# A change to a kernel

A Trainium2 kernel in raw Bass. Each change is traced through the code before it is run; then its result is given, and at the end why.

## The inputs

From the reference program:

~~~python
kernel_name = 'mk_gnn_resnorm_d4_gnn_r32_1c2ccd'
~~~

The reference program's inputs, by name, type and shape:

~~~text
x: float32 [50000, 64]
src: int32 [50000]
dst: int32 [50000]
edge_type_8: int32 [50000]
edge_weight1: float32 [50000, 1]
L1_gnn_W: float32 [8, 64, 64]
L2_gnn_eW1: float32 [129, 128]
L2_gnn_eb1: float32 [128]
L2_gnn_eW2: float32 [128, 128]
L2_gnn_eb2: float32 [128]
L2_gnn_nW1: float32 [192, 128]
L2_gnn_nb1: float32 [128]
L2_gnn_nW2: float32 [128, 64]
L2_gnn_nb2: float32 [64]
L3_gnn_W1: float32 [64, 64]
L3_gnn_b1: float32 [64]
L3_gnn_W2: float32 [64, 64]
L3_gnn_b2: float32 [64]
L3_gnn_W_emb: float32 [64, 64]
L3_gnn_b_emb: float32 [64]
~~~

## The kernel

This version passes the check below. Parts that the changes do not touch are left out, as marked.

~~~python
import numpy as np
import concourse.bass as bass
from concourse import mybir
# ... lines 4 to 9 stand in the diff
AX = mybir.AxisListType
P = 128
N = 50000
D = 64
HID = 128
REL = 8
QUAD = 4
QUADS = 98
ROUNDS = QUADS // 2
QE = QUAD * P
FULLQ = N // QE
RESTQ = N - FULLQ * QE
T = QUADS * QUAD
NR = P * T
PADKEY = NR - 1
NA = NR + P
CH = 28
CHUNKS = T // CH
CROUNDS = CHUNKS // 2
CW = CH * D
LASTP = P - 1
# ... lines 31 to 36 left out
def bc(ap, shape):
    return ap.to_broadcast(shape)
def flip128(nc, out, a, ident):
    return nc.tensor.matmul(out, a, ident, is_transpose=True, start=True, stop=True)
def clear(nc, sems):
    with nc.Block() as block:
        @block.gpsimd
# ... lines 44 to 52 stand in the diff
    return table[0:NR, :].rearrange("(p t) f -> p (t f)", p=P)[:, bass.ds(c * CW, CW)]
def one_hot(nc, K, high, low, columns, hot_high, hot_low):
    for j in range(QUAD):
# ... lines 56 to 58 left out
def edge_pass(nc, label, K, sources, key, sums, width, kind, zero=(), weights=None, degrees=False):
    ng = len(sources)
    nt = len(sums)
    with ExitStack() as ctx:
        def sb(name, shape, dt=F32):
            return ctx.enter_context(nc.sbuf_tensor(f"{label}_{name}", shape, dt))
        def ps(name, shape):
            return ctx.enter_context(nc.psum_tensor(f"{label}_{name}", shape, F32))
        sems = []
        def sem(name):
            sems.append(K["semaphore"](f"edge_{name}"))
            return sems[-1]
# ... lines 71 to 75 left out
        same = [sb(f"same{h}", [P, QUAD, P]) for h in range(2)]
        sidx = [sb(f"sidx{h}", [P, QUAD], I32) for h in range(2)]
        total = [sb(f"total{h}", [P, QUAD, width]) for h in range(2)]
        earlier = sb("earlier", [P, QUAD])
        scratch = sb("scratch", [P, P])
        away = sb("away", [P, QUAD])
        step = sb("step", [P, QUAD])
# ... lines 83 to 89 left out
        s_same = sem("same")
# ... lines 91 to 96 left out
        s_turn = sem("turn")
# ... lines 98 to 106 left out
        if kind == "mlp":
            s_ew = [sem(f"ew{h}") for h in range(2)]
            s_pt = sem("pt")
# ... lines 110 to 119 left out
            s_b2 = sem("b2")
            p_t = ps("p_t", [P, QE])
            p_1 = ps("p_1", [P, QE])
# ... lines 123 to 126 left out
            s_root = sem("root")
# ... lines 128 to 131 left out
        block = inner.enter_context(nc.Block())
# ... lines 133 to 136 left out
        def _(sp):
# ... lines 138 to 146 left out
            def body(i, first, last):
                for h in range(2):
                    q = i * 2 + h
                    if kind == "mlp":
                        if not first:
                            sp.wait_ge(s_p1, q - 1)
                        load_weights(q, h, RESTQ if last and h == 1 else QE)
                    if zero and h == 1 and not last:
                        if not first:
                            sp.wait_ge(s_sum, q - 2)
                        clear_piece(i)
# ... lines 158 to 184 left out
            def body(i, first, last):
                for h in range(2):
                    q = i * 2 + h
                    scatters = not (first and h == 0)
                    if scatters:
                        pool.wait_ge(s_sidx, q)
                        pool.wait_ge(s_total, q)
                    if not last:
                        pool.wait_ge(s_gidx, q + 3)
                        if kind == "rel":
                            pool.wait_ge(s_z, 4 * q + 4)
                        elif kind == "mlp":
                            pool.wait_ge(s_pt, q + 1)
                        else:
                            pool.wait_ge(s_sum, q + 1)
                        if not scatters:
                            pool.sem_inc(s_turn, 1)
                    for j in range(QUAD):
                        if scatters:
                            scatter_tile(q - 1, 1 - h, j, first and h == 1)
                        if not last:
                            gather_tile(h, j)
# ... lines 207 to 220 left out
            def hand_over(q, h, fresh):
                dve.wait_ge(s_cnt, 7 * q + 7)
                if not fresh:
                    scattered(dve, q)
                nc.vector.tensor_copy(sidx[h][:, :], target[h][:, :]).then_inc(s_sidx, 1)
                if kind == "mlp":
                    dve.wait_ge(s_sum, q + 1)
                    nc.vector.tensor_copy(total[h][:, :, :], p_sum[h][:, :, 0:width]).then_inc(s_total, 1)
# ... lines 229 to 297 left out
                nc.vector.tensor_scalar(K["dinv"][:, :], p_deg[:, 0:T], 1.0, None, ALU.add).then_inc(s_root, 1)
# ... lines 299 to 301 left out
        def _(pe):
            def spread(h):
                for j in range(QUAD):
                    last = nc.tensor.matmul(p_key[h][:, j, :], bc(keys[h][:, j:j + 1], [P, P]),
# ... lines 306 to 309 left out
            def body(i, first, last):
                for h in range(2):
# ... lines 312 to 329 left out
                        nc.tensor.matmul(p_1[:, :], weights["W1"][:, :], ht[:, :], start=True, stop=False)
# ... lines 331 to 343 left out
                    if kind == "rel":
                        def finish(j):
                            pe.wait_ge(s_ztb, 4 * q + j + 1)
                            for c in range(4):
                                mm = nc.tensor.matmul(p_sum[h][:, j, 0:D], ztb[j % 2][:, c, :],
                                                      weights["W"][:, c, :], start=c == 0, stop=c == 3)
                            return mm
                        for j in range(QUAD):
# ... lines 352 to 354 left out
                            for c in range(4):
                                mm = nc.tensor.matmul(
# ... lines 357 to 363 left out
                    else:
                        if degrees:
                            pe.wait_ge(s_hot, q + 1)
                            for j in range(QUAD):
                                mm = nc.tensor.matmul(p_deg[:, 0:T], hot_high[h][:, j, :], hot_low[h][:, j, :],
                                                      start=first and h == 0 and j == 0,
                                                      stop=last and h == 1 and j == QUAD - 1)
                            mm.then_inc(s_deg, 1)
                        message = e2 if kind == "mlp" else rows[h]
                        for j in range(QUAD):
                            mm = nc.tensor.matmul(p_sum[h][:, j, 0:width], same[h][:, j, :],
                                                  message[:, j, :], start=True, stop=True)
                        mm.then_inc(s_sum, 1)
            rounds(pe, ROUNDS, body)
        @block.scalar
        def _(act):
            def hand_over(q, h, fresh):
                act.wait_ge(s_sum, q + 1)
                if not fresh:
                    scattered(act, q)
                nc.scalar.copy(total[h][:, :, :], p_sum[h][:, :, 0:width]).then_inc(s_total, 1)
# ... lines 385 to 390 stand in the diff
                            nc.scalar.copy(ztb[j % 2][:, :, :], p_zt[j % 2][:, :, :]).then_inc(s_ztb, 1)
                    if kind == "mlp":
                        act.wait_ge(s_pt, q + 1)
                        if not (first and h == 0):
                            act.wait_ge(s_p1, q)
                        nc.scalar.copy(ht[:, :], p_t[:, :]).then_inc(s_ht, 1)
# ... lines 397 to 399 left out
                        nc.scalar.activation(e1[:, :], p_1[:, :], ACT.Silu,
                                             bias=weights["b1"][:, 0:1]).then_inc(s_e1, 1)
                        act.wait_ge(s_b2, q + 1)
# ... lines 403 to 410 stand in the diff
            if degrees:
                act.wait_ge(s_root, 1)
                nc.scalar.activation(K["dinv"][:, :], K["dinv"][:, :], ACT.Sqrt).then_inc(s_root, 1)
        inner.close()
        clear(nc, sems)
def prepare(nc, K, src, dst, rel, x, xp, y0, sums):
    with ExitStack() as ctx:
        def sb(name, shape, dt=F32):
            return ctx.enter_context(nc.sbuf_tensor(f"pre_{name}", shape, dt))
        sems = []
        def sem(name):
            sems.append(ctx.enter_context(nc.semaphore(f"pre_{name}")))
            return sems[-1]
        lists = (("src", src, PADKEY), ("dst", dst, PADKEY), ("rel", rel, 0))
        raw = [sb(f"raw_{n}", [QUADS, QE], I32) for n, _, _ in lists]
        rawf = [sb(f"rawf_{n}", [QUADS, QE]) for n, _, _ in lists]
# ... lines 427 to 432 left out
        sparei = sb("sparei", [P, 1], I32)
        hot_high = [sb(f"hot_high{h}", [P, QUAD, P], F16) for h in range(2)]
# ... lines 435 to 440 stand in the diff
        s_raw = sem("raw")
        s_x = sem("x")
        s_xp = sem("xp")
        s_y = sem("y")
        s_y0 = sem("y0")
# ... lines 446 to 452 stand in the diff
        s_v = sem("v")
        s_hot = sem("hot")
        s_deg = sem("deg")
        s_max = sem("max")
        s_root = sem("root")
        inner = ctx.enter_context(ExitStack())
        block = inner.enter_context(nc.Block())
        @block.gpsimd
        def _(pool):
            nc.gpsimd.memset(K["ident"][:, :], 0.0).then_inc(s_const, 1)
            nc.gpsimd.memset(K["before"][:, :], 1.0).then_inc(s_const, 1)
            pool.wait_ge(s_const, 2)
            nc.gpsimd.affine_select(out=K["ident"][:, :], in_=K["ident"][:, :],
                                    compare_op=ALU.not_equal, fill=1.0, base=0, pattern=[[-1, P]],
                                    channel_multiplier=1).then_inc(s_const, 1)
            nc.gpsimd.affine_select(out=K["before"][:, :], in_=K["before"][:, :],
                                    compare_op=ALU.is_gt, fill=0.0, base=0, pattern=[[-1, P]],
                                    channel_multiplier=1).then_inc(s_const, 1)
            nc.gpsimd.iota(iotai[:, :], [[1, T]], base=0, channel_multiplier=0).then_inc(s_const, 1)
            nc.gpsimd.iota(sparei[:, :], [[1, 1]], base=NR, channel_multiplier=1).then_inc(s_const, 1)
        @block.sync
        def _(sp):
# ... lines 475 to 481 left out
            for a in range(0, T * D, XW):
                for p0, p1 in ((0, 112), (112, LASTP)):
                    sp.dma_start(rows[p0:p1, a:a + XW], full[p0:p1, a:a + XW]).then_inc(s_x, 16)
            sp.dma_start(rows[LASTP:P, 0:LASTT * D],
                         x[LASTP * T:N, :].rearrange("(a n) f -> a (n f)", a=1)).then_inc(s_x, 16)
            sp.wait_ge(s_x, 16 * (2 * XPARTS + 1))
            to = xp.rearrange("(p t) f -> p (t f)", p=P)
            for n in range(XPARTS):
                sp.dma_start(to[:, n * XW:(n + 1) * XW], rows[:, n * XW:(n + 1) * XW]).then_inc(s_xp, 16)
            sp.wait_ge(s_zero, 1)
            for table in sums:
                flat = table.rearrange("(p t) f -> p (t f)", p=P)
                for a in range(0, flat.shape[1], PIECE):
                    sp.dma_start(flat[:, a:a + PIECE], K["zero"][:, :]).then_inc(s_clear, 16)
            to = y0.rearrange("(p t) f -> p (t f)", p=P)
            for n in range(XPARTS):
                sp.wait_ge(s_y, n + 1)
                sp.dma_start(to[:, n * XW:(n + 1) * XW], rows[:, n * XW:(n + 1) * XW]).then_inc(s_y0, 16)
            sp.wait_ge(s_y0, 16 * XPARTS)
# ... lines 501 to 506 stand in the diff
            nc.vector.memset(K["zero"][:, :], 0.0).then_inc(s_zero, 1)
            nc.vector.memset(K["eps"][:, :], EPS)
# ... lines 509 to 516 left out
            for n, name in enumerate(("src", "dst", "rel")):
                dve.wait_ge(s_pt, n + 1)
# ... lines 519 to 543 left out
            def body(i, first, last):
                for h in range(2):
                    q = i * 2 + h
                    if not first:
                        dve.wait_ge(s_deg, q - 1)
                    one_hot(nc, K, high[0], low[0], bass.ds(q, 1), hot_high[h], hot_low[h]).then_inc(s_hot, 1)
            rounds(dve, ROUNDS, body)
# ... lines 551 to 554 left out
            nc.vector.reciprocal(K["dis"][:, :], K["dis"][:, :]).then_inc(s_v, 1)
            dve.wait_ge(s_v, v + 2)
            nc.vector.tensor_tensor(K["dis"][:, :], K["dis"][:, :], present[:, :], ALU.mult).then_inc(s_v, 1)
            dve.wait_ge(s_v, v + 3)
            dve.wait_ge(s_xp, 16 * XPARTS)
            for n in range(XPARTS):
# ... lines 561 to 572 stand in the diff
            for n in range(3):
                pe.wait_ge(s_rawf, n + 1)
                for j in range(QUAD):
                    mm = flip128(nc, p_t[n][:, j, 0:QUADS], rawf[n][:, j * P:(j + 1) * P],
                                             K["ident"][0:QUADS, 0:QUADS])
                mm.then_inc(s_pt, 1)
            def body(i, first, last):
                for h in range(2):
                    q = i * 2 + h
                    pe.wait_ge(s_hot, q + 1)
                    for j in range(QUAD):
                        mm = nc.tensor.matmul(p_deg[:, 0:T], hot_high[h][:, j, :], hot_low[h][:, j, :],
                                              start=first and h == 0 and j == 0,
                                              stop=last and h == 1 and j == QUAD - 1)
                    mm.then_inc(s_deg, 1)
# ... lines 588 to 593 stand in the diff
            nc.scalar.activation(K["dis"][:, :], K["dis"][:, :], ACT.Sqrt).then_inc(s_root, 1)
        inner.close()
        clear(nc, sems)
def node_pass(nc, label, K, kind, ins, outs, weights=None, copy=None):
# ... lines 598 to 604 stand in the diff
        def sb(name, shape, dt=F32):
            return ctx.enter_context(nc.sbuf_tensor(f"{label}_{name}", shape, dt))
        def ps(name, shape):
            return ctx.enter_context(nc.psum_tensor(f"{label}_{name}", shape, F32))
        sems = []
        def sem(name):
# ... lines 611 to 621 stand in the diff
        s_done = sem("done")
        s_v = sem("v")
        s_w = sem("w")
        s_value = sem("value")
        s_c = sem("c")
        s_sq = sem("sq")
# ... lines 628 to 641 stand in the diff
            s_p = sem("p")
# ... lines 643 to 664 stand in the diff
                for n in of:
                    w = widths[n]
                    sp.dma_start(got[n][h][:, :, :].rearrange("p t f -> p (t f)"),
                                 ins[n][0:NR, :].rearrange("(p t) f -> p (t f)", p=P)[:, bass.ds(c * (CH * w), CH * w)]
                                 ).then_inc(signal[h], 16)
            def store(c, h):
                sp.wait_ge(s_done, c + 1)
                for n, table in enumerate(outs):
                    of = result[n][h][:, :, :].rearrange("p t f -> p (t f)")
                    if kind != "conv2":
                        sp.dma_start(chunk_of(table, c), of).then_inc(s_out[h], 16)
                        continue
                    full, tail = table
                    to = full[0:LASTP * T, :].rearrange("(p t) f -> p (t f)", p=LASTP)
                    sp.dma_start(to[0:112, bass.ds(c * CW, CW)], of[0:112, :]).then_inc(s_out[h], 16)
                    sp.dma_start(to[112:LASTP, bass.ds(c * CW, CW)], of[112:LASTP, :]).then_inc(s_out[h], 16)
                    sp.dma_start(tail.rearrange("(a t) f -> a (t f)", a=1)[:, bass.ds(c * CW, CW)],
                                 of[LASTP:P, :]).then_inc(s_out[h], 16)
                if copy is not None:
                    sp.dma_start(chunk_of(copy, c), of).then_inc(s_out[h], 16)
            load(0, 0, range(early), s_in)
            load(0, 0, range(early, len(ins)), s_late)
            if copy is not None:
                sp.dma_start(copy[NR:NA, :], K["zero"][:, 0:D]).then_inc(s_tail, 16)
            def body(i, first, last):
                for h in range(2):
                    c = i * 2 + h
# ... lines 692 to 698 stand in the diff
                                sp.wait_ge(s_value, c)
# ... lines 700 to 706 stand in the diff
            rounds(sp, CROUNDS, body)
            store(CHUNKS - 1, 1)
            for h in range(2):
                sp.wait_ge(s_out[h], 16 * stores * CROUNDS)
            if copy is not None:
                sp.wait_ge(s_tail, 16)
            if kind == "conv2":
                full, tail = outs[0]
                sp.dma_start(full[LASTP * T:N, :].rearrange("(a n) f -> a (n f)", a=8),
                             tail[0:LASTT, :].rearrange("(a n) f -> a (n f)", a=8)).then_inc(s_tail, 16)
                sp.wait_ge(s_tail, 16)
        @block.vector
        def _(dve):
            def scale_of(name, c):
                return bc(K[name][:, bass.ds(c * CH, CH)].unsqueeze(2), [P, CH, D])
# ... lines 722 to 728 stand in the diff
                if kind == "norm0":
                    v = value[h][:, :, :]
                    nc.vector.tensor_tensor(v, g[1], g[2], ALU.add).then_inc(s_v, 1)
                    dve.wait_ge(s_v, 2 * c + 1)
                    nc.vector.tensor_tensor(v, v, scale_of("dis", c), ALU.mult).then_inc(s_v, 1)
                    dve.wait_ge(s_v, 2 * c + 2)
                    nc.vector.tensor_tensor(v, v, g[0], ALU.add).then_inc(s_value, 1)
# ... lines 736 to 803 stand in the diff
                                     bias=K["eps"][:, 0:1]).then_inc(s_std, 1)
            def to_sbuf(i, k, first):
                m, c, h, b, n = place(i, k)
# ... lines 807 to 827 stand in the diff
                    m, c, h, b, n = place(i, k)
                    if not (last and k == NS - 1):
                        to_sbuf(i, k + 1, first)
                    if kind == "mlp":
                        act.wait_ge(s_p, m + 1)
                        if not (first and k < 2):
# ... lines 834 to 854 stand in the diff
                return
            def flip(i, k, first):
                m, c, h, b, n = place(i, k)
                if n == 0:
# ... lines 859 to 878 stand in the diff
                pe.wait_ge(s_t, m + 1)
# ... lines 880 to 904 stand in the diff
                    if not (last and k == NS - 1):
                        flip(i, k + 1, first)
                    if kind == "mlp":
                        first_product(i, k, first)
                        if not (first and k == 0):
# ... lines 910 to 916 stand in the diff
                second_product(CROUNDS - 1, NS - 1, False)
        inner.close()
        clear(nc, sems)
def gnn(nc, x, src, dst, rel, ew, W, eW1, eb1, eW2, eb2, nW1, nb1, nW2, nb2, W1, b1, W2, b2, We, be, out):
# ... lines 921 to 926 left out
    x3 = table("x3")
    y3 = table("y3")
    y4 = table("y4")
    tail = table("out_tail", T)
# ... lines 931 to 933 left out
    sums3 = [table(f"sums3_{n}", NA) for n in range(2)]
    sums4 = [table(f"sums4_{n}", NA) for n in range(2)]
    with ExitStack() as ctx:
        def sb(name, shape, dt=F32):
            return ctx.enter_context(nc.sbuf_tensor(name, shape, dt))
        K = {name: sb(name, shape) for name, shape in (
            ("ident", [P, P]), ("before", [P, P]), ("iota", [P, T]), ("spare", [P, 1]), ("eps", [P, 1]),
            ("src", [P, QUAD, QUADS]), ("dst", [P, QUAD, QUADS]),
            ("rel", [P, QUAD, QUADS]), ("dis", [P, T]), ("dinv", [P, T]), ("zero", [P, PIECE]))}
# ... lines 943 to 954 left out
        we1 = sb("we1", [P, HID])
        we1d = sb("we1d", [1, HID])
# ... lines 957 to 982 stand in the diff
        node_pass(nc, "n1", K, "norm0", [xp] + sums0, [x1], copy=sums1[0])
        edge_pass(nc, "e1", K, [(x1, K["srci"])], K["dst"], sums1, D, "rel", zero=sums2, weights={"W": wrel})
        node_pass(nc, "n2", K, "norm", sums1, [x2])
        edge_pass(nc, "e2", K, [(x2, K["srci"]), (x2, K["dsti"])], K["src"], sums2, HID, "mlp",
# ... lines 987 to 997 stand in the diff
def kernel(**inputs):
    import numpy as _np
# ... lines 1000 to 1014 left out
~~~

## The check

Each version is built for the chip and then run in the instruction-level simulator with its race detector on. The run must end, and the outputs must be finite and agree with the reference within bounds. A version can fail by a data race, a semaphore race, a deadlock, NaN or inf, wrong values, a read of memory that it has not written, or a refusal by the build. The simulator fills memory that was never written with NaN and refuses most reads of bytes that still belong to an earlier tile. The race detector takes semaphore waits and drains, with what follows from them, as order. Queue order serves between TensorE's matmuls and transposes, except in the row-tile case below; on another engine it does not order a compute instruction's write after an earlier compute instruction's read, whatever the distance. It also counts as data races, when nothing orders them, two engines on one PSUM bank and 32-partition quadrant, reads included; two matmuls from different row tiles of one tiling mode into one bank and quadrant; and two Pool instructions in which different Q7 cores both read or both write the same 16 partitions, the cores being counted from each operand's start partition. A wait on an engine's compute instruction covers its earlier compute instructions. Most reads of SBUF or PSUM bytes last written under another tensor's name are refused, padding included.

## Change 1, to the kernel above

~~~diff
--- before.py
+++ after.py
@@ -4,6 +4,7 @@
 from contextlib import ExitStack
 F32 = mybir.dt.float32
 F16 = mybir.dt.float16
+BF16 = mybir.dt.bfloat16
 I32 = mybir.dt.int32
 ALU = mybir.AluOpType
 ACT = mybir.ActivationFunctionType
@@ -44,9 +45,10 @@
         def _(pool):
             for s in sems:
                 pool.sem_clear(s)
-def rounds(eng, count, body):
-    body(0, True, False)
-    with eng.Fori(1, count - 1) as i:
+def rounds(eng, count, body, alone=1):
+    for i in range(alone):
+        body(i, i == 0, False)
+    with eng.Fori(alone, count - 1) as i:
         body(i, False, False)
     body(count - 1, False, True)
 def chunk_of(table, c):
@@ -385,6 +387,8 @@
             def body(i, first, last):
                 for h in range(2):
                     q = i * 2 + h
+                    if kind != "mlp" and not (first and h == 0):
+                        hand_over(q - 1, 1 - h, first)
                     if kind == "rel":
                         for j in range(QUAD):
                             act.wait_ge(s_zt, 4 * q + j + 1)
@@ -403,8 +407,6 @@
                         if not (first and h == 0):
                             act.wait_ge(s_sum, q)
                         nc.scalar.activation(e2[:, :, :], biased[:, :, :], ACT.Silu).then_inc(s_e2, 1)
-                    if kind != "mlp" and not (first and h == 0):
-                        hand_over(q - 1, 1 - h, first)
             rounds(act, ROUNDS, body)
             if kind != "mlp":
                 hand_over(QUADS - 1, 1, False)
@@ -435,6 +437,8 @@
         hot_low = [sb(f"hot_low{h}", [P, QUAD, T], F16) for h in range(2)]
         xall = sb("xall", [P, T, D])
         present = sb("present", [P, T])
+        part16 = sb("part16", [3, D], BF16)
+        kept = sb("kept", [3, D])
         p_t = [ctx.enter_context(nc.psum_tensor(f"pre_p_t{k}", [P, QUAD, P], F32)) for k in range(3)]
         p_deg = ctx.enter_context(nc.psum_tensor("pre_p_deg", [P, 512], F32))
         s_padded = sem("padded")
@@ -446,7 +450,8 @@
         s_zero = sem("zero")
         s_clear = sem("clear")
         s_weights = sem("weights")
-        s_inc = sem("inc")
+        s_bias = sem("bias")
+        s_blank = sem("blank")
         s_const = sem("const")
         s_rawf = sem("rawf")
         s_pt = sem("pt")
@@ -501,6 +506,8 @@
             sp.wait_ge(s_clear, 16 * len(sums) * (NA * D // P // PIECE))
         @block.vector
         def _(dve):
+            for weights in K["diagonal"]:
+                nc.vector.memset(weights, 0.0).then_inc(s_blank, 1)
             for n, (_, _, pad) in enumerate(lists):
                 nc.vector.memset(raw[n][:, :], pad).then_inc(s_padded, 1)
             nc.vector.memset(xall[96:P, LASTT:T, :], 0.0).then_inc(s_padded, 1)
@@ -561,12 +568,31 @@
                 part = xall[:, n * XC:(n + 1) * XC, :]
                 nc.vector.tensor_tensor(part, part, bc(K["dis"][:, n * XC:(n + 1) * XC].unsqueeze(2), [P, XC, D]),
                                         ALU.mult).then_inc(s_y, 1)
-            resn, rese, inc = K["residuals"]
-            nc.vector.tensor_copy(resn[0:D, :], K["ident"][0:D, 0:D])
-            nc.vector.tensor_copy(inc[0:D, :], K["ident"][0:D, 0:D]).then_inc(s_inc, 1)
-            dve.wait_ge(s_inc, 1)
+            w2e, biases = K["residual"], K["biases"]
             dve.wait_ge(s_weights, 16 * len(K["loads"]))
-            nc.vector.tensor_tensor(rese[:, :], rese[:, :], inc[:, :], ALU.add)
+            nc.vector.tensor_tensor(w2e[D:P, :], w2e[D:P, :], K["ident"][D:P, D:P], ALU.add)
+            nc.vector.memset(K["ones3"][:, :], 1.0)
+            b = 0
+            def step(op):
+                nonlocal b
+                op.then_inc(s_bias, 1)
+                b += 1
+                dve.wait_ge(s_bias, b)
+            for parts, to in biases:
+                if len(parts) > 1:
+                    step(nc.vector.tensor_tensor(parts[0][:, :], parts[0][:, :], parts[1][:, :], ALU.add))
+                rest = parts[0]
+                for r in range(3):
+                    step(nc.vector.tensor_copy(part16[:, :], rest[:, :]))
+                    if r < 2:
+                        step(nc.vector.tensor_tensor(rest[:, :], rest[:, :], part16[:, :], ALU.subtract))
+                    if r == 0:
+                        step(nc.vector.tensor_scalar(kept[:, :], part16[:, :], K["ident"][0:3, 0:1], None, ALU.mult))
+                    else:
+                        step(nc.vector.scalar_tensor_tensor(out=kept[:, :], in0=part16[:, :],
+                                                            scalar=K["ident"][0:3, r:r + 1], in1=kept[:, :],
+                                                            op0=ALU.mult, op1=ALU.add))
+                step(nc.vector.tensor_copy(to[:, :, :], bc(kept[:, :].unsqueeze(1), [3, QUAD, D])))
         @block.tensor
         def _(pe):
             pe.wait_ge(s_const, 6)
@@ -588,6 +614,7 @@
             rounds(pe, ROUNDS, body)
         @block.scalar
         def _(act):
+            act.wait_ge(s_blank, 2)
             for to, of in K["loads"]:
                 act.dma_start(to, of).then_inc(s_weights, 16)
             act.wait_ge(s_max, 1)
@@ -598,7 +625,6 @@
     dense = kind in ("mlp", "conv1", "conv2")
     conv = kind in ("conv1", "conv2")
     normed = kind != "conv1"
-    wide = kind in ("mlp", "conv2")
     NQ = CH // QUAD
     NS = 2 * NQ
     with ExitStack() as ctx:
@@ -611,11 +637,14 @@
             sems.append(K["semaphore"](f"node_{name}"))
             return sems[-1]
         widths = [t.shape[1] for t in ins]
+        late = 1 if kind == "conv2" else 0
+        early = len(ins) - late
         got = [[sb(f"in{n}_{h}", [P, CH, w]) for h in range(2)] for n, w in enumerate(widths)]
         result = [[sb(f"out{n}_{h}", [P, CH, D]) for h in range(2)] for n in range(len(outs))]
         value = [sb(f"value{h}", [P, CH, D]) for h in range(2)]
         s_in = [sem(f"in{h}") for h in range(2)]
         s_late = [sem(f"late{h}") for h in range(2)]
+        s_beside = sem("beside")
         s_out = [sem(f"out{h}") for h in range(2)]
         s_turn = sem("turn")
         s_tail = sem("tail")
@@ -628,14 +657,13 @@
         s_var = sem("var")
         s_std = sem("std")
         s_x3 = sem("x3")
-        cent = sb("cent", [P, CH, D])
+        cent = [sb(f"cent{h}", [P, CH, D]) for h in range(2)]
         sq = sb("sq", [P, CH, D])
         mean = sb("mean", [P, CH])
         var = sb("var", [P, CH])
         std = sb("std", [P, CH])
-        rstd = sb("rstd", [P, CH])
+        rstd = [sb(f"rstd{h}", [P, CH]) for h in range(2)]
         if dense:
-            s_ones = sem("ones")
             s_z = sem("z")
             s_pt = sem("pt")
             s_t = sem("t")
@@ -643,22 +671,23 @@
             s_u = sem("u")
             s_q = sem("q")
             s_o = sem("o")
-            z = [sb(f"z{h}", [P, CH, D]) for h in range(2)] if conv else None
-            flat_a = [sb(f"flat_a{n}", [P, QE]) for n in range(NQ)] if wide else None
-            flat_x = [sb(f"flat_x{n}", [D + 1, QE]) for n in range(NQ)]
-            p_a = [ps(f"p_a{b}", [P, QE]) for b in range(2)] if wide else None
-            p_x = [ps(f"p_x{b}", [P, QE]) for b in range(2)]
-            p_o = [ps(f"p_o{b}", [P, QUAD, P]) for b in range(2)]
+            zx = [sb(f"zx{h}", [P, CH, P if kind == "conv2" else D]) for h in range(2)] if conv else None
+            XQ = QE if kind == "conv2" else QE // 2
+            flat_x = [sb(f"flat_x{n}", [P, XQ]) for n in range(NQ)]
+            p_x = [ps(f"p_x{b}", [P, 512]) for b in range(2)]
+            p_o = [ps(f"p_o{b}", [P, 2 * QUAD, D]) for b in range(2)]
             if kind == "mlp":
+                flat_a = [sb(f"flat_a{n}", [P, QE]) for n in range(NQ)]
                 u = [sb(f"u{b}", [P, QE]) for b in range(2)]
+                p_a = [ps(f"p_a{b}", [P, QE]) for b in range(2)]
                 p_1 = [ps(f"p_1{b}", [P, QE]) for b in range(2)]
         inner = ctx.enter_context(ExitStack())
         block = inner.enter_context(nc.Block())
         stores = 3 if kind == "conv2" else len(outs) + (copy is not None)
-        late = 1 if kind == "conv2" else 0
-        early = len(ins) - late
         def place(i, k):
             return i * NS + k, i * 2 + k // NQ, (k // NQ) % 2, k % 2, k % NQ
+        def slot(j):
+            return slice((j % 2 * 2 + j // 2) * P, (j % 2 * 2 + j // 2 + 1) * P)
         @block.sync
         def _(sp):
             def load(c, h, of, signal):
@@ -692,7 +721,7 @@
                     if not (last and h == 1):
                         if not (first and h == 0):
                             if kind == "mlp":
-                                sp.wait_ge(s_pt, c * NQ)
+                                sp.wait_ge(s_o, c * NQ)
                             elif conv:
                                 sp.wait_ge(s_z, c)
                             else:
@@ -700,7 +729,7 @@
                         load(c + 1, 1 - h, range(early), s_in)
                         if late:
                             if not (first and h == 0):
-                                sp.wait_ge(s_pt, c * NQ)
+                                sp.wait_ge(s_beside, c)
                             load(c + 1, 1 - h, range(early, len(ins)), s_late)
                     if not (first and h == 0):
                         store(c - 1, 1 - h)
@@ -722,7 +751,7 @@
             def before(i, k, first):
                 c = i * 2 + k
                 h = k % 2
-                g = [got[n][h][:, :, :] for n in range(len(ins))]
+                g = [got[n][h][:, :, :] for n in range(early)]
                 if kind == "mlp":
                     return
                 dve.wait_ge(s_in[h], 16 * early * (i + k // 2 + 1))
@@ -736,68 +765,132 @@
                 elif kind == "norm":
                     nc.vector.tensor_tensor(value[h][:, :, :], g[0], g[1], ALU.add).then_inc(s_value, 1)
                 else:
-                    if not (first and k < 2):
+                    if k >= 2:
                         dve.wait_ge(s_pt, (c - 1) * NQ)
-                    v = z[h][:, :, :]
+                    v = zx[h][:, :, 0:D]
                     nc.vector.tensor_tensor(v, g[0], g[1], ALU.add).then_inc(s_v, 1)
                     dve.wait_ge(s_v, c + 1)
                     nc.vector.tensor_tensor(v, v, scale_of("dinv", c), ALU.mult).then_inc(s_z, 1)
-            def center(i, h):
-                c = i * 2 + h
-                if dense:
-                    dve.wait_ge(s_o, (c + 1) * NQ)
-                else:
-                    dve.wait_ge(s_value, c + 1)
+            def means(c, h):
                 nc.vector.tensor_reduce(mean[:, :], value[h][:, :, :], AX.X, ALU.add).then_inc(s_w, 1)
                 dve.wait_ge(s_w, 3 * c + 1)
                 nc.vector.tensor_scalar(mean[:, :], mean[:, :], 1.0 / D, None, ALU.mult).then_inc(s_w, 1)
+            def center(c, h, first):
                 dve.wait_ge(s_w, 3 * c + 2)
-                nc.vector.tensor_tensor(cent[:, :, :], value[h][:, :, :],
+                if not dense and not first:
+                    dve.wait_ge(s_done, c - 1)
+                nc.vector.tensor_tensor(cent[h][:, :, :], value[h][:, :, :],
                                         bc(mean[:, :].unsqueeze(2), [P, CH, D]), ALU.subtract).then_inc(s_c, 1)
-            def norm(i, h, first):
-                c = i * 2 + h
+            def variance(c):
                 dve.wait_ge(s_sq, c + 1)
                 nc.vector.tensor_reduce(var[:, :], sq[:, :, :], AX.X, ALU.add).then_inc(s_var, 1)
+            def scale(c, h):
                 dve.wait_ge(s_std, c + 1)
-                nc.vector.reciprocal(rstd[:, :], std[:, :]).then_inc(s_w, 1)
+                nc.vector.reciprocal(rstd[h][:, :], std[:, :]).then_inc(s_w, 1)
+            def norm(c, h, written):
                 dve.wait_ge(s_w, 3 * c + 3)
-                if not first:
-                    dve.wait_ge(s_out[h], 16 * stores * i)
-                op = nc.vector.tensor_tensor(result[0][h][:, :, :], cent[:, :, :],
-                                             bc(rstd[:, :].unsqueeze(2), [P, CH, D]), ALU.mult)
+                if written is not None:
+                    dve.wait_ge(s_out[h], 16 * stores * written)
+                op = nc.vector.tensor_tensor(result[0][h][:, :, :], cent[h][:, :, :],
+                                             bc(rstd[h][:, :].unsqueeze(2), [P, CH, D]), ALU.mult)
+                op.then_inc(s_x3 if kind == "mlp" else s_done, 1)
+            def scaled(c, h):
+                dve.wait_ge(s_x3, c + 1)
+                nc.vector.tensor_tensor(result[1][h][:, :, :], result[0][h][:, :, :],
+                                        scale_of("dinv", c), ALU.mult).then_inc(s_done, 1)
+            def out_of(i, k, first):
+                m, c, h, b, n = place(i, k)
+                part = slice(n * QUAD, (n + 1) * QUAD)
+                if n == 0:
+                    dve.wait_ge(s_in[h], 16 * early * (i + 1))
+                    if not first:
+                        dve.wait_ge(s_c, c - 1)
+                dve.wait_ge(s_q, m + 1)
+                nc.vector.tensor_tensor(value[h][:, part, :], p_o[b][:, 0:QUAD, :], got[0][h][:, part, :],
+                                        ALU.add).then_inc(s_o, 1)
+            def finish(c, h, n, written):
+                if n == 0:
+                    dve.wait_ge(s_o, (c + 1) * NQ)
+                    means(c, h)
+                if n == 1:
+                    center(c, h, True)
+                if n == 3:
+                    variance(c)
+                if n == 5:
+                    scale(c, h)
+                    norm(c, h, written)
+                if n == 6:
+                    scaled(c, h)
+            def body(i, first, last):
                 if kind == "mlp":
-                    op.then_inc(s_x3, 1)
-                    dve.wait_ge(s_x3, c + 1)
-                    op = nc.vector.tensor_tensor(result[1][h][:, :, :], result[0][h][:, :, :],
-                                                 scale_of("dinv", c), ALU.mult)
-                op.then_inc(s_done, 1)
-            if dense:
-                for n in range(NQ):
-                    op = nc.vector.memset(flat_x[n][D:D + 1, :], 1.0)
-                op.then_inc(s_ones, 1)
-            def body(i, first, last):
+                    for k in range(NS):
+                        m, c, h, b, n = place(i, k)
+                        out_of(i, k, first)
+                        if h == 1:
+                            finish(c - 1, 0, n, None if first else i)
+                        elif not first:
+                            finish(c - 1, 1, n, i - 1 if type(i) is not int or i > 1 else None)
+                    return
                 for h in range(2):
                     c = i * 2 + h
-                    if conv and not (last and h == 1):
-                        before(i, h + 1, first)
-                    if normed:
-                        center(i, h)
-                        if not dense and not (last and h == 1):
-                            before(i, h + 1, first)
-                        norm(i, h, first)
-                    else:
+                    if not normed:
+                        if not last:
+                            before(i, h + 2, first)
                         dve.wait_ge(s_o, (c + 1) * NQ)
                         if not first:
                             dve.wait_ge(s_out[h], 16 * stores * i)
                         nc.vector.tensor_tensor(result[0][h][:, :, :], value[h][:, :, :],
                                                 scale_of("dinv", c), ALU.mult).then_inc(s_done, 1)
+                        continue
+                    if dense:
+                        dve.wait_ge(s_o, (c + 1) * NQ)
+                    else:
+                        dve.wait_ge(s_value, c + 1)
+                    means(c, h)
+                    center(c, h, first)
+                    if dense and not last:
+                        before(i, h + 2, first)
+                    if not dense and not (last and h == 1):
+                        before(i, h + 1, first)
+                    variance(c)
+                    scale(c, h)
+                    if dense:
+                        norm(c, h, None if first else i)
             before(0, 0, True)
-            rounds(dve, CROUNDS, body)
+            if conv:
+                before(0, 1, True)
+            rounds(dve, CROUNDS, body, alone=2 if kind == "mlp" else 1)
+            if kind == "mlp":
+                for n in range(NQ):
+                    finish(CHUNKS - 1, 1, n, CROUNDS - 1)
+        @block.gpsimd
+        def _(pool):
+            if dense and not late:
+                return
+            def body(i, first, last):
+                for h in range(2):
+                    c = i * 2 + h
+                    if late:
+                        pool.wait_ge(s_late[h], 16 * (i + 1))
+                        if not first:
+                            pool.wait_ge(s_pt, (c - 1) * NQ)
+                        pool.sem_inc(s_turn, 1)
+                        nc.gpsimd.tensor_copy(zx[h][:, :, D:P], got[early][h][:, :, :]).then_inc(s_beside, 1)
+                        continue
+                    pool.wait_ge(s_w, 3 * c + 3)
+                    pool.wait_ge(s_c, c + 1)
+                    if not first:
+                        pool.wait_ge(s_out[h], 16 * stores * i)
+                    pool.sem_inc(s_turn, 1)
+                    nc.gpsimd.tensor_tensor(result[0][h][:, :, :], cent[h][:, :, :],
+                                            bc(rstd[h][:, :].unsqueeze(2), [P, CH, D]), ALU.mult
+                                            ).then_inc(s_done, 1)
+            rounds(pool, CROUNDS, body)
         @block.scalar
         def _(act):
-            def square(c):
+            def square(c, h):
                 act.wait_ge(s_c, c + 1)
-                nc.scalar.activation(sq[:, :, :], cent[:, :, :], ACT.Square).then_inc(s_sq, 1)
+                nc.scalar.activation(sq[:, :, :], cent[h][:, :, :], ACT.Square).then_inc(s_sq, 1)
             def root(c):
                 act.wait_ge(s_var, c + 1)
                 nc.scalar.activation(std[:, :], var[:, :], ACT.Sqrt, scale=1.0 / D,
@@ -807,21 +900,20 @@
                 act.wait_ge(s_pt, m + 1)
                 if not (first and k < NQ):
                     act.wait_ge(s_q, m + 1 - NQ)
-                if wide:
-                    w = D if kind == "conv2" else P
-                    nc.scalar.copy(flat_a[n][0:w, :], p_a[b][0:w, :])
-                nc.scalar.copy(flat_x[n][0:D, :], p_x[b][0:D, :]).then_inc(s_t, 1)
+                if kind == "mlp":
+                    nc.scalar.copy(flat_a[n][:, :], p_a[b][:, :])
+                nc.scalar.copy(flat_x[n][:, :], p_x[b][:, 0:XQ]).then_inc(s_t, 1)
             def out_of(i, k, first):
                 m, c, h, b, n = place(i, k)
                 act.wait_ge(s_q, m + 1)
                 if n == 0 and not (first and k < NS):
                     act.wait_ge(s_c if normed else s_done, c - 1)
-                nc.scalar.activation(value[h][:, n * QUAD:(n + 1) * QUAD, :], p_o[b][:, :, 0:D],
+                nc.scalar.activation(value[h][:, n * QUAD:(n + 1) * QUAD, :], p_o[b][:, 0:QUAD, :],
                                      ACT.Relu if kind == "conv1" else ACT.Copy).then_inc(s_o, 1)
             def body(i, first, last):
                 if not dense:
                     for h in range(2):
-                        square(i * 2 + h)
+                        square(i * 2 + h, h)
                         root(i * 2 + h)
                     return
                 for k in range(NS):
@@ -834,21 +926,21 @@
                             act.wait_ge(s_q, m - 1)
                         nc.scalar.activation(u[b][:, :], p_1[b][:, :], ACT.Silu,
                                              bias=weights["b1"][:, 0:1]).then_inc(s_u, 1)
-                    if not (first and k == 0):
+                    if conv and not (first and k == 0):
                         out_of(i, k - 1, first)
                     if normed and not (first and h == 0):
-                        if n == 3:
-                            square(c - 1)
-                        if n == 5:
+                        if n == 2:
+                            square(c - 1, 1 - h)
+                        if n == 4:
                             root(c - 1)
             if dense:
                 to_sbuf(0, 0, True)
             rounds(act, CROUNDS, body)
-            if dense:
+            if conv:
                 out_of(CROUNDS - 1, NS - 1, False)
-                if normed:
-                    square(CHUNKS - 1)
-                    root(CHUNKS - 1)
+            if dense and normed:
+                square(CHUNKS - 1, 1)
+                root(CHUNKS - 1)
         @block.tensor
         def _(pe):
             if not dense:
@@ -859,20 +951,23 @@
                     if kind == "mlp":
                         pe.wait_ge(s_in[h], 16 * early * (i + k // NS + 1))
                     if late:
-                        pe.wait_ge(s_late[h], 16 * late * (i + k // NS + 1))
+                        pe.wait_ge(s_beside, c + 1)
                     if conv:
                         pe.wait_ge(s_z, c + 1)
                 if not (first and k < 2):
                     pe.wait_ge(s_t, m - 1)
                 pe.sem_inc(s_turn, 1)
-                x_of = {"mlp": got[0], "conv1": z, "conv2": got[-1]}[kind]
-                a_of = {"mlp": got[-1], "conv1": None, "conv2": z}[kind]
-                for j in range(QUAD):
+                for j in range(0, QUAD, 1 if kind == "conv2" else 2):
                     t = n * QUAD + j
-                    if wide:
-                        w = D if kind == "conv2" else P
-                        flip128(nc, p_a[b][0:w, j * P:(j + 1) * P], a_of[h][:, t, :], K["ident"][:, :])
-                    mm = flip128(nc, p_x[b][0:D, j * P:(j + 1) * P], x_of[h][:, t, :], K["ident"][:, :])
+                    if kind == "conv2":
+                        of, at = zx[h][:, t, :], j
+                    elif kind == "conv1":
+                        of, at = zx[h][:, t:t + 2, :].rearrange("p t f -> p (t f)"), j // 2
+                    else:
+                        of, at = got[0][h][:, t:t + 2, :].rearrange("p t f -> p (t f)"), j // 2
+                        for jj in (j, j + 1):
+                            flip128(nc, p_a[b][:, slot(jj)], got[1][h][:, n * QUAD + jj, :], K["ident"][:, :])
+                    mm = flip128(nc, p_x[b][:, at * P:(at + 1) * P], of, K["ident"][:, :])
                 mm.then_inc(s_pt, 1)
             def first_product(i, k, first):
                 m, c, h, b, n = place(i, k)
@@ -880,25 +975,28 @@
                 if not (first and k < 2):
                     pe.wait_ge(s_u, m - 1)
                 nc.tensor.matmul(p_1[b][:, :], weights["Wa"][:, :], flat_a[n][:, :], start=True, stop=False)
-                nc.tensor.matmul(p_1[b][:, :], weights["Wx"][:, :], flat_x[n][0:D, :], start=False,
-                                 stop=True).then_inc(s_p, 1)
+                for e in range(2):
+                    mm = nc.tensor.matmul(p_1[b][:, e * 2 * P:(e + 1) * 2 * P],
+                                          weights["Wx"][:, e, :], flat_x[n][:, :],
+                                          start=False, stop=e == 1)
+                mm.then_inc(s_p, 1)
             def second_product(i, k, first):
                 m, c, h, b, n = place(i, k)
-                pe.wait_ge(s_t, m + 1)
-                if kind == "mlp":
-                    pe.wait_ge(s_u, m + 1)
+                pe.wait_ge(s_u if kind == "mlp" else s_t, m + 1)
                 if not (first and k < 2):
                     pe.wait_ge(s_o, m - 1)
-                for j in range(QUAD):
-                    part = slice(j * P, (j + 1) * P)
-                    mm = nc.tensor.matmul(p_o[b][:, j, 0:D], flat_x[n][0:D + 1, part],
-                                          weights["res"][0:D + 1, :], start=True, stop=not wide)
-                    if kind == "mlp":
-                        mm = nc.tensor.matmul(p_o[b][:, j, 0:D], u[b][:, part], weights["W2"][:, :],
-                                              start=False, stop=True)
-                    elif kind == "conv2":
-                        mm = nc.tensor.matmul(p_o[b][:, j, 0:D], flat_a[n][0:D, part], weights["W2"][0:D, :],
-                                              start=False, stop=True)
+                nc.tensor.matmul(p_o[b][:, 0:QUAD, :], K["ones3"][:, :], weights["b"][:, :, :],
+                                 start=True, stop=False)
+                if kind == "conv1":
+                    for j in range(0, QUAD, 2):
+                        mm = nc.tensor.matmul(p_o[b][:, j:j + 2, :], flat_x[n][:, j // 2 * P:(j // 2 + 1) * P],
+                                              weights["W"][:, :], start=False, stop=j == QUAD - 2)
+                else:
+                    of = u[b] if kind == "mlp" else flat_x[n]
+                    for j in range(QUAD):
+                        part = slot(j) if kind == "mlp" else slice(j * P, (j + 1) * P)
+                        mm = nc.tensor.matmul(p_o[b][:, j, :], of[:, part], weights["W"][:, :],
+                                              start=False, stop=j == QUAD - 1)
                 mm.then_inc(s_q, 1)
             def body(i, first, last):
                 for k in range(NS):
@@ -910,7 +1008,6 @@
                             second_product(i, k - 1, first)
                     else:
                         second_product(i, k, first)
-            pe.wait_ge(s_ones, 1)
             flip(0, 0, True)
             rounds(pe, CROUNDS, body)
             if kind == "mlp":
@@ -957,26 +1054,28 @@
         we2 = sb("we2", [P, HID])
         be1 = sb("be1", [P, 1])
         be2 = sb("be2", [P, HID])
-        wnx = sb("wnx", [D, HID])
+        wnx = sb("wnx", [P, 2, HID])
         wna = sb("wna", [HID, HID])
         wn2 = sb("wn2", [HID, D])
         bn1 = sb("bn1", [P, 1])
-        w1b = sb("w1b", [D + 1, D])
-        w2 = sb("w2", [D, D])
-        resn = sb("resn", [D + 1, D])
-        rese = sb("rese", [D + 1, D])
-        inc = sb("inc", [D + 1, D])
-        K["residuals"] = (resn, rese, inc)
-        def row(a):
-            return a.rearrange("(a n) -> a n", a=1)
+        w1 = sb("w1", [P, 2 * D])
+        w2e = sb("w2e", [P, D])
+        bias = {name: sb(f"bias_{name}", [3, D]) for name in ("n2", "1", "2", "emb")}
+        bias16 = {name: sb(f"bias16_{name}", [3, QUAD, D], BF16) for name in ("n2", "1", "2")}
+        K["ones3"] = sb("ones3", [3, P], BF16)
+        K["diagonal"] = (w1[:, :], wnx[:, :, :])
+        K["residual"] = w2e
+        K["biases"] = (((bias["n2"],), bias16["n2"]), ((bias["1"],), bias16["1"]),
+                       ((bias["2"], bias["emb"]), bias16["2"]))
         def column(a):
             return a.rearrange("(n a) -> n a", a=1)
         loads = ((wrel[:, :, :], W.rearrange("(c r) i h -> (r i) c h", r=2)), (we1[:, :], eW1[0:2 * D, :]),
                  (we1d[:, :], eW1[2 * D:2 * D + 1, :]), (we2[:, :], eW2), (be1[:, :], column(eb1)),
-                 (be2[:, :], eb2.partition_broadcast(P)), (wnx[:, :], nW1[0:D, :]), (wna[:, :], nW1[D:D + HID, :]),
-                 (wn2[:, :], nW2), (bn1[:, :], column(nb1)), (w1b[0:D, :], W1), (w1b[D:D + 1, :], row(b1)),
-                 (w2[:, :], W2), (resn[D:D + 1, :], row(nb2)), (rese[0:D, :], We), (rese[D:D + 1, :], row(b2)),
-                 (inc[D:D + 1, :], row(be)))
+                 (be2[:, :], eb2.partition_broadcast(P)), (wnx[0:D, 0, :], nW1[0:D, :]), (wnx[D:P, 1, :], nW1[0:D, :]),
+                 (wna[:, :], nW1[D:D + HID, :]), (wn2[:, :], nW2), (bn1[:, :], column(nb1)),
+                 (w1[0:D, 0:D], W1), (w1[D:P, D:P], W1), (w2e[0:D, :], W2), (w2e[D:P, :], We),
+                 (bias["n2"][:, :], nb2.partition_broadcast(3)), (bias["1"][:, :], b1.partition_broadcast(3)),
+                 (bias["2"][:, :], b2.partition_broadcast(3)), (bias["emb"][:, :], be.partition_broadcast(3)))
         K["loads"] = loads
         prepare(nc, K, src, dst, rel, x, xp, y0, sums0)
         edge_pass(nc, "e0", K, [(y0, K["dsti"])], K["src"], sums0, D, "plain", zero=sums1[1:], degrees=True)
@@ -987,11 +1086,11 @@
                   zero=sums3[1:],
                   weights={"W1": we1, "w1d": we1d, "W2": we2, "b1": be1, "b2": be2, "ew": ew})
         node_pass(nc, "n3", K, "mlp", [x2] + sums2, [x3, y3], copy=sums3[0],
-                  weights={"Wx": wnx, "Wa": wna, "W2": wn2, "b1": bn1, "res": resn})
+                  weights={"Wx": wnx, "Wa": wna, "b1": bn1, "W": wn2, "b": bias16["n2"]})
         edge_pass(nc, "e3", K, [(y3, K["srci"])], K["dst"], sums3, D, "plain", zero=sums4[1:])
-        node_pass(nc, "n4", K, "conv1", sums3, [y4], copy=sums4[0], weights={"res": w1b})
+        node_pass(nc, "n4", K, "conv1", sums3, [y4], copy=sums4[0], weights={"W": w1, "b": bias16["1"]})
         edge_pass(nc, "e4", K, [(y4, K["srci"])], K["dst"], sums4, D, "plain")
-        node_pass(nc, "n5", K, "conv2", sums4 + [x3], [(out, tail)], weights={"W2": w2, "res": rese})
+        node_pass(nc, "n5", K, "conv2", sums4 + [x3], [(out, tail)], weights={"W": w2e, "b": bias16["2"]})
 _INS = ["x", "src", "dst", "edge_type_8", "edge_weight1", "L1_gnn_W", "L2_gnn_eW1", "L2_gnn_eb1",
         "L2_gnn_eW2", "L2_gnn_eb2", "L2_gnn_nW1", "L2_gnn_nb1", "L2_gnn_nW2", "L2_gnn_nb2",
         "L3_gnn_W1", "L3_gnn_b1", "L3_gnn_W2", "L3_gnn_b2", "L3_gnn_W_emb", "L3_gnn_b_emb"]
~~~

### Trace

1. Hunks in order.
   - `BF16` and `rounds(..., alone=1)` are added.
   - Edge pass: the ScalarE `hand_over(q - 1)` moves ahead of the `ztb` copies.
   - `prepare`: adds `part16`, `kept`, `s_bias`, `s_blank`, memsets of `w1`/`wnx`, and the bias split into three bf16 rows.
   - `node_pass`: doubles `cent` and `rstd`, adds `s_beside`, `zx` and `slot`, and changes the shapes of `p_o` and `flat_x`.
   - VectorE is rescheduled (`finish`, `out_of`, `before` two ahead). A GpSimd block appears. ScalarE squares at n=2 and roots at n=4.
   - TensorE transposes in pairs, uses split `Wx` and adds the bias by a K=3 product.
   - `gnn`: new weights, loads and bias tables.

2. Constants: T=392, CH=28, CHUNKS=14, CROUNDS=7, NQ=7, NS=14. With `alone=2` VectorE runs i=0,1, a loop over 2..5, then 6. The other engines run 0, 1..5, 6. Every engine covers all 14 chunks.

3. Edge move, kind "rel": can `hand_over(q-1)` block the copies it now precedes? It needs `s_sum` >= q, from the products of q-1, whose `ztb` copies came in the previous trip. The scatter it depends on is of an earlier quad, in a Pool trip gated by earlier `s_z`. The body of `scattered` is not printed, but no printed wait there needs `ztb` of q. For "plain" nothing lay between the two positions.

4. `prepare`: do the zero fills race the loads into `w1` and `wnx`? Two memsets increment `s_blank`, and ScalarE does `act.wait_ge(s_blank, 2)` before its first `dma_start`. VectorE waits 16*len(loads) before touching `w2e` or a bias. `ident` reaches VectorE through `s_const` 6, TensorE and `s_pt`. `w2e[D:P]` and `ident[D:P, D:P]` both start at partition 64, so quadrants match.

5. Bias split: r=0 stores bf16(rest), subtracts it, and keeps it on row 0 by `ident[0:3, 0:1]`. r=1 and r=2 add rows 1 and 2. Each op is followed by its own `s_bias` wait, so rewriting `part16` follows its reads. The rows of `kept` are exact bf16 values; a product with three ones sums them. The embedding bias is added first for "2".

6. PSUM: `p_o` is 8*64*4 = 2048 bytes, one bank; "mlp" uses 2 each of `p_x`, `p_o`, `p_a`, `p_1`, all 8. The bias product has `start=True` over columns 0..255 and later products have `start=False`. The Trainium skill's PSUM page says a set bit accumulates, so all four quarters add onto the bias. `p_1` is likewise opened over all 512 columns by `Wa`. The K=3 operands start at partition 0, as do the K=128 ones, so no different row tile of one mode appears.

7. Layout, "mlp": pair (0,1) goes to `flat_x` columns 0..127 and (2,3) to 128..255, even rows 0..63, odd rows 64..127. `Wx[:, 0]` is nonzero on the low half, giving tokens 0,2 in columns 0..255; `Wx[:, 1]` gives 1,3 in 256..511. `slot` maps 0,1,2,3 to blocks 0,2,1,3, which agrees. The residual is now `got[0]`, added by VectorE. "conv1" uses block-diagonal `w1`; its output [P,2,64] and moving [P,128] both have 128 elements. "conv2" stacks z over x3 against W2 over We+I.

8. "mlp" input reuse: `load(c+1)` waits `s_o` >= 7c. For c=1 that is 7, so chunk 0 has been added by VectorE and its transposes precede `s_q`. `got[0]` and `got[1]` are both free.

9. "mlp" results: finish(0) at i=0 needs no store. At i=1,h=0 finish(1) passes None. At i=2,h=0 finish(3) waits for 1 store on half 1 (chunk 1). At i=1,h=1 finish(2) waits for 1 on half 0. The tail finish(13) waits for 6: chunks 1,3,...,11. All three stores are counted by `stores`.

10. Does "mlp" cycle? ScalarE at n=2 waits `s_c`, from `center` after `out_of` n=1. That needs `second_product` 1, run in TensorE step 2 behind flip 3 and `first_product` 2; those need `to_sbuf` 1 and 2 and silu 0, all done. ScalarE at n=4 needs `variance` after `out_of` 3, which needs silu 3 and `to_sbuf` 4, again done. At the chunk end flip needs `load(c+1)`, released by `s_o` 7c and the preceding store's `s_done` c-1. No loop closes.

11. Write after read on VectorE. `mean` for c+1 follows `variance(c)`, which waits `s_sq`, and the square waited for `s_c`. In "mlp" `value[h]` waits `s_c` c-1. `cent[h]`, `rstd[h]` in "conv2": norm(c-2) lacks its own wait, but later `s_w` waits are on later VectorE instructions and so cover it. In "mlp" `scaled` waits `s_x3`. `std` is rewritten only after `s_var` of a later `variance`, behind the reciprocal.

12. Norm on GpSimd (n1, n2): it waits `s_w` 3c+3, `s_c` c+1 and the stores of its half. VectorE rewrites `cent[h]` only after `s_done` >= c-1: for c=2, value 1, chunk 0. `rstd[h]` follows. Operands are SBUF only and start at partition 0, so each Q7 core keeps its partitions.

13. "conv2": GpSimd copies x3 into `zx[h][:, :, D:P]` after `s_late` and, past the first round, `s_pt` >= 7(c-1); VectorE writes columns 0..63 under the same bound. TensorE waits both `s_beside` c+1 and `s_z` c+1. SP reloads after `s_beside` c.

14. `before` two ahead: chunk c+2 needs `load(c+2)` in SP trip c+1, behind store(c-1), which needs `s_done` c, already given. `s_in` counts i+2 for k=2,3 fit. At the last round no call is made. `s_turn` now has two incrementing engines in "conv2", but no printed line waits on it.

15. Space: "mlp" trades 7168 bytes of `flat_x` for `cent`, and "conv2" grows by about 7 KiB to 136 KiB of large tiles. `PIECE` is not printed, so the total cannot be formed; the growth is small.

16. Forecast: no fault follows from the printed lines. The riskiest new access is the rewrite of `cent[h]` while GpSimd may still read it, closed by `dve.wait_ge(s_done, c - 1)`. Residual doubt lies in the builder's view of the mixed matmul shapes and in unprinted edge lines. A pass is expected.

Verdict before the run: it passes the check (chance of passing: 79 in 100).

### Result

The version passed the check.

## Why change 1 passed

A near version failed with a data race:

~~~text
PsumBankConflict: PSUM bank conflict (core 0): PE WRITE(n3_p_10) and the earlier PE WRITE(n3_p_10) both use PSUM bank 6, partitions 0-31, and nothing orders them: the earlier instruction is PE instruction #6886 and engine PE is only synchronized with PE instructions through #6878. PSUM collision: two Tensor Engine matmuls from different row tiles (stationary operands at SBUF partitions 0 and 64, tiling mode 64x128) write the same PSUM bank quadrant (partitions 0-127 and 0-127) without ordering. The PE array runs different row tiles of one tiling mode concurrently; on trn2 this is NRT error 1004 (PSUM_COLLISION) at 4 or more fp32 columns per matmul and silently wrong sums at 1-2 columns.
[cut]
~~~

From that version to this one:

~~~diff
--- before.py
+++ after.py
@@ -507,5 +507,6 @@
         @block.vector
         def _(dve):
-            nc.vector.memset(K["diagonal"][:, :], 0.0).then_inc(s_blank, 1)
+            for weights in K["diagonal"]:
+                nc.vector.memset(weights, 0.0).then_inc(s_blank, 1)
             for n, (_, _, pad) in enumerate(lists):
                 nc.vector.memset(raw[n][:, :], pad).then_inc(s_padded, 1)
@@ -614,5 +615,5 @@
         @block.scalar
         def _(act):
-            act.wait_ge(s_blank, 1)
+            act.wait_ge(s_blank, 2)
             for to, of in K["loads"]:
                 act.dma_start(to, of).then_inc(s_weights, 16)
@@ -977,6 +978,6 @@
                 for e in range(2):
                     mm = nc.tensor.matmul(p_1[b][:, e * 2 * P:(e + 1) * 2 * P],
-                                          weights["Wx"][e * D:(e + 1) * D, :],
-                                          flat_x[n][e * D:(e + 1) * D, :], start=False, stop=e == 1)
+                                          weights["Wx"][:, e, :], flat_x[n][:, :],
+                                          start=False, stop=e == 1)
                 mm.then_inc(s_p, 1)
             def second_product(i, k, first):
@@ -1054,5 +1055,5 @@
         be1 = sb("be1", [P, 1])
         be2 = sb("be2", [P, HID])
-        wnx = sb("wnx", [P, HID])
+        wnx = sb("wnx", [P, 2, HID])
         wna = sb("wna", [HID, HID])
         wn2 = sb("wn2", [HID, D])
@@ -1063,5 +1064,5 @@
         bias16 = {name: sb(f"bias16_{name}", [3, QUAD, D], BF16) for name in ("n2", "1", "2")}
         K["ones3"] = sb("ones3", [3, P], BF16)
-        K["diagonal"] = w1
+        K["diagonal"] = (w1[:, :], wnx[:, :, :])
         K["residual"] = w2e
         K["biases"] = (((bias["n2"],), bias16["n2"]), ((bias["1"],), bias16["1"]),
@@ -1071,5 +1072,5 @@
         loads = ((wrel[:, :, :], W.rearrange("(c r) i h -> (r i) c h", r=2)), (we1[:, :], eW1[0:2 * D, :]),
                  (we1d[:, :], eW1[2 * D:2 * D + 1, :]), (we2[:, :], eW2), (be1[:, :], column(eb1)),
-                 (be2[:, :], eb2.partition_broadcast(P)), (wnx[0:D, :], nW1[0:D, :]), (wnx[D:P, :], nW1[0:D, :]),
+                 (be2[:, :], eb2.partition_broadcast(P)), (wnx[0:D, 0, :], nW1[0:D, :]), (wnx[D:P, 1, :], nW1[0:D, :]),
                  (wna[:, :], nW1[D:D + HID, :]), (wn2[:, :], nW2), (bn1[:, :], column(nb1)),
                  (w1[0:D, 0:D], W1), (w1[D:P, D:P], W1), (w2e[0:D, :], W2), (w2e[D:P, :], We),
~~~

The easiest place to break is `first_product`, where two products with `e` = 0 and 1 write the two column halves of one bank, `p_1[b]`, with no wait between them. In this version each takes `weights["Wx"][:, e, :]` and `flat_x[n][:, :]`, so both stationary operands span 128 partitions from partition 0. The zero halves of `wnx` select the even or the odd tokens. They are sound because `K["diagonal"]` includes `wnx[:, :, :]`, both memsets raise `s_blank`, and `act.wait_ge(s_blank, 2)` precedes the loads of `wnx[0:D, 0, :]` and `wnx[D:P, 1, :]`.

The near version sliced `weights["Wx"][e * D:(e + 1) * D, :]` and the matching half of `flat_x`. Its message names exactly that: stationary operands at partitions 0 and 64, tiling mode 64x128, both writing `n3_p_10`, bank 6. The disjoint column halves did not help, since the conflict is counted by bank and quadrant.

The deciding rule is in the message, in the check's description and in the Trainium skill's page on PSUM: different row tiles of one tiling mode may not write one bank and quadrant unordered. Queue order between TensorE instructions does not serve there.

On a chip. No chip run of this version is shown, and a pass in the simulator leaves that open.

The trace in hindsight. The forecast was right. Step 6 decided it: the `K=128` operands start at partition 0, so "no different row tile of one mode appears"; steps 4 and 7 add the zero fill and the half-zero `Wx`. Step 6 names no slice of `Wx`, and step 16 calls the rewrite of `cent[h]` the riskiest access instead.

Step 15 is false in "to 136 KiB of large tiles": `got` 42, `result` 14, `value` 14, `zx` 28, `flat_x` 14, `cent` 14 and `sq` 7 make 133 KiB. The growth of about 7 KiB is right.

Step 3 rests partly on the unprinted `scattered`, and step 15 on the unprinted `PIECE`. The pass settles for the check the doubts about space, the edge reordering and the mixed matmul shapes.

To carry over. When small-K matmuls are packed by slicing operands at different start partitions, check whether unordered products from different row tiles write one PSUM bank and quadrant, even in disjoint columns. If full-height operands with zero halves replace them, check that the zeros are written and ordered before the loads.
